# A change to a kernel

A Trainium2 kernel in raw Bass. Each change is traced through the code before it is run; then its result is given, and at the end why.

## The inputs

From the reference program:

~~~python
kernel_name = 'mk_prb_d1_jaxref_r8_bd8a87'
~~~

The reference program's inputs, by name, type and shape:

~~~text
L0_attn_x: float32 [8, 512, 128]
L0_attn_W1q: float32 [128, 128]
L0_attn_b1q: float32 [128]
L0_attn_W2q: float32 [128, 128]
L0_attn_b2q: float32 [128]
L0_attn_W1k: float32 [128, 128]
L0_attn_b1k: float32 [128]
L0_attn_W2k: float32 [128, 128]
L0_attn_b2k: float32 [128]
L0_attn_W1v: float32 [128, 128]
L0_attn_b1v: float32 [128]
L0_attn_W2v: float32 [128, 128]
L0_attn_b2v: float32 [128]
L0_attn_ln_w: float32 [128]
L0_attn_ln_b: float32 [128]
L0_ffn_Ws1: float32 [128, 512]
L0_ffn_bs1: float32 [512]
L0_ffn_Ws2: float32 [256, 128]
L0_ffn_bs2: float32 [128]
L0_ffn_We1: float32 [12, 128, 768]
L0_ffn_be1: float32 [12, 768]
L0_ffn_We2: float32 [12, 384, 128]
L0_ffn_be2: float32 [12, 128]
L0_ffn_Wr: float32 [128, 12]
L0_ffn_br: float32 [12]
~~~

## The kernel

This version passes the check below. Parts that the changes do not touch are left out, as marked.

~~~python
import concourse.bass as bass
from concourse import mybir
from contextlib import ExitStack
P = 128
BATCH, SEQ, D = 8, 512, 128
TOKENS = BATCH * SEQ
TPB = SEQ // P
TILES = TOKENS // P
E, TOP = 12, 2
HS, HR = 2 * D, 3 * D
CS, CR = HS // P, HR // P
SLOTS = 256
SUB = SLOTS // P
EXPERT_TILES = (TOP * TOKENS + E * (SLOTS - 1)) // SLOTS
ALL_SLOTS = EXPERT_TILES * SLOTS
SUBTILES = ALL_SLOTS // P
EPS = 1e-5
INV_SCALE = 1.0 / float(128 * 256) ** 0.5
INV_TAU = 1.0 / 1.5
MASKED = -3.0e38
ASSIGN = TOP * TILES
ET = E * TILES
PAIRS = BATCH // 2
E_PAIRS = EXPERT_TILES // 2
CHUNK = 8
INV_RING = 4
INV_STEPS = ASSIGN // CHUNK
RING = 2
WEIGHT_RING = 4
E_TURNS = (EXPERT_TILES - 2) // WEIGHT_RING
C_ID = 0
C_MASK = C_ID + P
C_BEFORE = C_MASK + SEQ
C_REV = C_BEFORE + P
C_TILE = C_REV + ET
C_IOTA = C_TILE + EXPERT_TILES * E
C_TOKEN = C_IOTA + P
C_ALL = C_TOKEN + ASSIGN
# ... lines 39 to 41 left out
B_ALL = B_S1 + 2 * CS
R_BR = 0
R_B2V = R_BR + E
R_LNW = R_B2V + D
R_LNB = R_LNW + D
R_BS2 = R_LNB + D
R_ALL = R_BS2 + D
W1_ALL = 2 * HR + 2 * CR
W2_ALL = CR * D + D
def block_kernel(nc, x, w1, w2, ws1, ws2, expert1, expert2, wr, consts, bias_cols, bias_rows, out):
    fp32, fp32r, fp16 = mybir.dt.float32, mybir.dt.float32r, mybir.dt.float16
    i32, u32 = mybir.dt.int32, mybir.dt.uint32
    ALU, ACT, AX = mybir.AluOpType, mybir.ActivationFunctionType, mybir.AxisListType
# ... lines 55 to 57 left out
    xn_rows = nc.dram_tensor("xn_rows", [TOKENS, D], fp32, kind="Internal").ap()
    slot_y = nc.dram_tensor("slot_y", [ALL_SLOTS, D], fp32, kind="Internal").ap()
# ... lines 60 to 64 left out
    with ctx:
        def sb(name, shape, dt=fp32):
            return ctx.enter_context(nc.sbuf_tensor(name, shape, dt))
        def sem(name):
            return ctx.enter_context(nc.semaphore(name))
        def sems(*names):
            return [sem(n) for n in names]
        x_all = sb("x_all", [P, TILES, D])
        xT_hi, xT_lo = sb("xT_hi", [P, TOKENS], fp32r), sb("xT_lo", [P, TOKENS], fp32r)
# ... lines 74 to 84 left out
        wr_sb = sb("wr_sb", [P, E])
        cst = sb("cst", [P, C_ALL])
        bcol = sb("bcol", [P, B_ALL])
# ... lines 88 to 93 left out
        before16, ones16, zeros16, iota16 = (sb(n, [P, P], fp16) for n in ("before16", "ones16", "zeros16", "iota16"))
        qbias = sb("qbias", [P, 1])
        lnb_bs2 = sb("lnb_bs2", [P, D])
        half_neg = sb("half_neg", [P, TILES])
        table_in = sb("table_in", [P, 1])
        x_stats = sb("x_stats", [P, TILES, 6])
        x_mean, x_rstd, x_shift = (sb(n, [P, TILES]) for n in ("x_mean", "x_rstd", "x_shift"))
        var_eps, diff = sb("var_eps", [P, TILES]), sb("diff", [P, TILES])
        xn_all = acc
        xnT_st = sb("xnT_st", [P, 2, SEQ])
        scratch = sb("scratch", [P, 9 * ET])
        lg, lg2, hit, total, cum, pos, ones_et = (scratch[:, n * ET:(n + 1) * ET] for n in range(7))
        picked = hit
        best = sb("best", [P, TOP, TILES])
        first = sb("first", [P, TILES])
        choice = scratch[:, 7 * ET:9 * ET].rearrange("p (k n) -> p k n", k=TOP)
        taken = sb("taken", [P, ET], fp16)
        cnt_f, tiles_f, tile_end, run_off = (sb(n, [P, E]) for n in ("cnt_f", "tiles_f", "tile_end", "run_off"))
        cnt_i, tiles_i = sb("cnt_i", [P, E], i32), sb("tiles_i", [P, E], i32)
        slot_f = sb("slot_f", [P, TOP, TILES])
        slot = sb("slot", [P, TOP, TILES], u32)
        ended = scratch[:, 2 * W1_ALL:2 * W1_ALL + EXPERT_TILES * E]
        owner_f = sb("owner_f", [P, EXPERT_TILES])
        owner = sb("owner", [P, EXPERT_TILES], i32)
        gap, ratio, denom = (sb(n, [P, TILES]) for n in ("gap", "ratio", "denom"))
        weight = sb("weight", [P, TOP, TILES])
        h_sb = sb("h_sb", [P, 2, SEQ])
        kT_st = h_sb
        gate_sb = sb("gate_sb", [P, 2, SEQ])
        sT = sb("sT", [P, 2, TPB, SEQ])
        act_sb = sT[:, 1, :, :].rearrange("p (u c) s -> p u c s", u=2)
        eact = sT[:, 0, 0:CR, :].rearrange("p c (u s) -> p u c s", u=2)
        slot_i, high_i, low_i = (sb(n, [P, ASSIGN], i32) for n in ("slot_i", "high_i", "low_i"))
        high, low16 = sb("high", [P, ASSIGN]), sb("low16", [P, ASSIGN], fp16)
        high_st, token_st = sb("high_st", [P, INV_RING, CHUNK]), sb("token_st", [P, INV_RING, CHUNK])
        low_hot = sT[:, 0, :, :].rearrange("p t s -> p (t s)").bitcast(fp16).rearrange(
            "p (n r) -> p n r", r=P)[:, 0:INV_RING * CHUNK, :].rearrange("p (u c) r -> p u c r", u=INV_RING)
        high_token = sT[:, 1, :, :].rearrange("p t s -> p (t s)").bitcast(fp16)[:, 0:INV_RING * CHUNK * SUBTILES].rearrange(
            "p (u c a) -> p u c a", u=INV_RING, a=SUBTILES)
        slot_token = sb("slot_token", [P, SUBTILES], u32)
        spare = sT[:, 1, :, :].rearrange("p t s -> p (t s)")
        e1_sb = [scratch[:, 0:W1_ALL], scratch[:, W1_ALL:2 * W1_ALL], spare[:, 2 * W2_ALL:2 * W2_ALL + W1_ALL],
                 cst[:, C_BEFORE:C_BEFORE + W1_ALL]]
        e1_hi, e1_lo = sb("e1_hi", [P, 2, 2 * HR], fp32r), sb("e1_lo", [P, 2, 2 * HR], fp32r)
        eb1 = sb("eb1", [P, 2, 2 * CR])
        e2_sb = [xnT_st[:, 0, :], xnT_st[:, 1, :], spare[:, 0:W2_ALL], spare[:, W2_ALL:2 * W2_ALL]]
        idx_st = sb("idx_st", [P, 2, SUB], u32)
        xs_sb = sb("xs_sb", [P, 2, SUB, D])
        xsT_hi, xsT_lo = sb("xsT_hi", [P, 2, SLOTS], fp32r), sb("xsT_lo", [P, 2, SLOTS], fp32r)
        egate = gate_sb[:, :, 0:SLOTS]
        ys_sb = h_sb[:, 1, :].rearrange("p (u s d) -> p u s d", u=2, d=D)
        o_stats = sb("o_stats", [P, 2 * TPB, 6])
        o_mean, o_rstd, o_shift, o_var_eps, o_diff = (sb(n, [P, 2 * TPB]) for n in ("o_mean", "o_rstd", "o_shift", "o_var_eps", "o_diff"))
        y_st = scratch[:, 0:2 * TOP * SEQ].rearrange("p (u k t d) -> p u k t d", u=2, k=TOP, d=D)
        bank = [ctx.enter_context(nc.psum_tensor(f"bank{i}", [P, 512], fp32)) for i in range(8)]
        const_in, bias_in, w1_in, w_in = sems("const_in", "bias_in", "w1_in", "w_in")
        x_in = [sem(f"x_in{q}") for q in range(4)]
        set_up, cast, w_high, w_low = sems("set_up", "cast", "w_high", "w_low")
        a_stat, a_step, a_var, a_rstd, a_shift = sems("a_stat", "a_step", "a_var", "a_rstd", "a_shift")
        a_xn, a_xn_act, a_tr, a_st, a_hi, a_lo, a_lg = sems("a_xn", "a_xn_act", "a_tr", "a_st", "a_hi", "a_lo", "a_lg")
        kept = sem("kept")
        b_h, b_gelu, b_o, b_evac = sems("b_h", "b_gelu", "b_o", "b_evac")
        r_step, r_taken, r_rank, r_slot, r_split, r_owner, r_gap, r_exp = sems(
            "r_step", "r_taken", "r_rank", "r_slot", "r_split", "r_owner", "r_gap", "r_exp")
        i_st, i_high, i_mm, i_done, i_map = sems("i_st", "i_high", "i_mm", "i_done", "i_map")
        e_x, e_st = (sems(f"{n}0", f"{n}1") for n in ("e_x", "e_st"))
# ... lines 160 to 167 left out
        f_weight, f_scaled, f_w, f_y0, f_y1, f_res, stored = sems(
            "f_weight", "f_scaled", "f_w", "f_y0", "f_y1", "f_res", "stored")
        B_ITEMS, D_ITEMS = 3 * BATCH, CS * BATCH
        def expert_tile(i, n):
            return WEIGHT_RING * i + n, n % WEIGHT_RING, i + n // WEIGHT_RING, WEIGHT_RING // 2 * i + n // 2
        SCORE_BANKS = (2, 3, 6, 7)
        SIDE_PAIRS = TILES // 2
        QT = TILES // 4
        HALF = TILES // 2
        block = ctx.enter_context(nc.Block())
        @block.sync
        def _(sp):
            for s in e_st:
                sp.sem_inc(s, 16)
            for q in range(4):
                sp.dma_start(x_all[:, q * QT:(q + 1) * QT, :], x_tiled[:, q * QT:(q + 1) * QT, :]).then_inc(x_in[q], 16)
            sp.dma_start(cst[:, :], consts).then_inc(const_in, 16)
            sp.dma_start(wr_sb[:, :], wr).then_inc(bias_in, 16)
            sp.dma_start(brow[:, :], bias_rows).then_inc(bias_in, 16)
            sp.dma_start(bcol[:, :], bias_cols).then_inc(bias_in, 16)
            for n in range(3):
                sp.dma_start(w1_sb[:, n * D:(n + 1) * D], w1[n]).then_inc(w1_in, 16)
# ... lines 190 to 197 left out
            def owner_rows(j):
                return ds(sp.value_load(owner[0:1, ds(j, 1)], min_val=0, max_val=E - 1) * P, P)
            def load_first(t):
                j, k, _, _ = t
                rows = owner_rows(j)
                if not (isinstance(j, int) and j < WEIGHT_RING):
                    sp.wait_ge(e_wlo, CR * (j - 1))
                    sp.sem_inc(wait_holder, 1)
                sp.dma_start(e1_sb[k], expert1_rows[rows, :]).then_inc(e_w1[k], 16)
            def load_second(t):
                j, k, _, _ = t
                rows = owner_rows(j)
                if not (isinstance(j, int) and j < WEIGHT_RING):
                    sp.wait_ge(e_yev, j - 1)
                    sp.sem_inc(wait_holder, 1)
                sp.dma_start(e2_sb[k], expert2_rows[rows, :]).then_inc(e_w2[k], 16)
            def store(t):
                j, k, _, _ = t
                sp.wait_ge(e_yev, j + 1 + RING)
                sp.dma_start(slot_y_tiled[:, ds(j * SUB, SUB), :], ys_sb[:, k % 2, :, :]).then_inc(e_st[k % 2], 16)
            sp.wait_ge(r_owner, 1)
            sp.wait_ge(r_slot, 1)
            for n in range(2):
                load_first(expert_tile(0, n))
            sp.wait_ge(a_lo, BATCH)
            sp.wait_ge(a_lg, BATCH)
            for n in range(2):
                load_second(expert_tile(0, n))
            sp.wait_ge(i_map, 1)
            for n in range(2, WEIGHT_RING):
                load_first(expert_tile(0, n))
                load_second(expert_tile(0, n))
            TURNS = (EXPERT_TILES - WEIGHT_RING) // WEIGHT_RING
            with sp.Fori(0, TURNS) as i:
                for n in range(WEIGHT_RING):
                    load_first(expert_tile(i, n + WEIGHT_RING))
                    store(expert_tile(i, n))
                    load_second(expert_tile(i, n + WEIGHT_RING))
            for n in range(WEIGHT_RING * TURNS, EXPERT_TILES):
# ... lines 237 to 240 left out
            def store_sums(b):
                sp.dma_start(out_tiled[:, ds(b * TPB, TPB), :], acc[:, ds(b * TPB, TPB), :]).then_inc(stored, 16)
            with sp.Fori(0, BATCH - 1) as b:
                sp.wait_ge(f_res, b + 1)
                store_sums(b)
            sp.wait_ge(f_y1, BATCH)
            store_sums(BATCH - 1)
            sp.wait_ge(stored, 16 * BATCH)
        @block.gpsimd
        def _(pool):
            nc.gpsimd.memset(half_neg[:, :], -0.5).then_inc(set_up, 1)
            nc.gpsimd.memset(ones16[:, :], 1.0).then_inc(set_up, 1)
            nc.gpsimd.memset(zeros16[:, :], 0.0).then_inc(set_up, 1)
            nc.gpsimd.memset(ones_et[:, :], 1.0).then_inc(set_up, 1)
            pool.wait_ge(set_up, 4)
            def a_root(q):
                at = slice(q * QT, (q + 1) * QT)
                pool.wait_ge(a_var, q + 1)
                nc.gpsimd.tensor_tensor(x_rstd[:, at], var_eps[:, at], half_neg[:, at], ALU.pow).then_inc(a_rstd, 1)
            def a_low(b):
                pool.wait_ge(a_hi, b + 1)
                at = slice(b * SEQ, (b + 1) * SEQ)
                nc.gpsimd.tensor_tensor(xT_lo[:, at], xnT_st[:, b % 2, :], xT_hi[:, at].bitcast(fp32), ALU.subtract).then_inc(a_lo, 1)
            a_root(0)
            a_root(1)
            a_low(0)
            a_root(2)
            a_low(1)
            a_low(2)
            a_root(3)
            for b in range(3, BATCH):
                a_low(b)
            pool.wait_ge(w_high, 1)
            nc.gpsimd.tensor_tensor(w1_lo[:, :], w1_sb[:, :], w1_hi[:, :].bitcast(fp32), ALU.subtract).then_inc(w_low, 1)
            pool.wait_ge(w_high, 3)
            nc.gpsimd.tensor_tensor(ws1_lo[:, :], ws1_sb[:, :], ws1_hi[:, :].bitcast(fp32), ALU.subtract).then_inc(w_low, 1)
            def gather_rows(j, u):
                pool.wait_ge(e_tr, j + 1)
                nc.gpsimd.tensor_copy(idx_st[:, u, :], slot_token[:, ds(j * SUB, SUB)]).then_inc(e_idx, 1)
                pool.wait_ge(e_idx, j + 1)
                pool.sem_inc(wait_holder, 1)
                for s in range(SUB):
                    nc.gpsimd.indirect_dma_start(xs_sb[:, u, s, :], None, xn_rows,
                                                 bass.IndirectOffsetOnAxis(ap=idx_st[:, u, s:s + 1], axis=0)).then_inc(e_x[u], 16)
            def prepare(i):
                at = ds(2 * i, 2)
                nc.gpsimd.tensor_tensor(acc[:, at, :], x_all[:, at, :], lnb_bs2[:, :].unsqueeze(1).to_broadcast([P, 2, D]),
                                        ALU.add).then_inc(e_side, 1)
                nc.gpsimd.tensor_tensor(v_all[:, at, :], v_all[:, at, :],
                                        brow[:, R_B2V:R_B2V + D].unsqueeze(1).to_broadcast([P, 2, D]), ALU.add).then_inc(e_side, 1)
            pool.wait_ge(i_map, 1)
            pool.wait_ge(kept, 16 * 4)
# ... lines 293 to 303 left out
            for b in range(BATCH):
                if b >= 2:
                    pool.wait_ge(f_y1, b - 1)
                for k in range(TOP):
                    for t in range(TPB):
# ... lines 309 to 311 left out
                        if b % 2 == 1 and (k, t) == (0, 2):
                            pool.wait_ge(c_var, b // 2 + 1)
                            nc.gpsimd.tensor_tensor(o_rstd[:, :], o_var_eps[:, :], half_neg[:, 0:2 * TPB], ALU.pow).then_inc(c_rstd, 1)
        @block.scalar
        def _(act):
            for s in (b_gelu, b_evac, e_xhi, e_gate, c_on, d_gate):
                act.sem_inc(s, RING)
            def a_normal(b):
                t = b * TPB + TPB - 1
                act.wait_ge(a_shift, t // QT + 1)
                nc.scalar.activation(xn_all[:, t, :], x_all[:, t, :], ACT.Identity, bias=x_shift[:, t:t + 1],
                                     scale=x_rstd[:, t:t + 1]).then_inc(a_xn_act, 1)
            def a_out(b):
                act.wait_ge(a_tr, b + 1)
                if b >= 2:
                    act.wait_ge(a_lg, b - 1)
                    act.wait_ge(a_lo, b - 1)
                nc.scalar.activation(xnT_st[:, b % 2, :], bank[4 + b % 2][:, :], ACT.Copy).then_inc(a_st, 1)
                nc.scalar.activation(xT_hi[:, b * SEQ:(b + 1) * SEQ], bank[4 + b % 2][:, :], ACT.Copy).then_inc(a_hi, 1)
            a_normal(0)
            a_normal(1)
            for b in range(BATCH - 2):
                a_normal(b + 2)
                a_out(b)
            act.wait_ge(w1_in, 16 * 3)
            nc.scalar.activation(w1_hi[:, :], w1_sb[:, :], ACT.Copy).then_inc(w_high, 1)
            for b in range(BATCH - 2, BATCH):
                a_out(b)
            act.wait_ge(bias_in, 48)
            nc.scalar.mul(qbias[:, :], bcol[:, B_2:B_2 + 1], INV_SCALE).then_inc(w_high, 1)
            act.wait_ge(w_in, 16 * 5)
            nc.scalar.activation(ws1_hi[:, :], ws1_sb[:, :], ACT.Copy).then_inc(w_high, 1)
            act.wait_ge(w_high, 3)
            def gelu(m, n, h):
                act.wait_ge(b_h, m + 1)
                act.wait_ge(b_o, m + 1)
                nc.scalar.activation(h_sb[:, h, :], bank[h][:, :], ACT.Gelu, bias=bcol[:, B_1 + n:B_1 + n + 1]).then_inc(b_gelu, 1)
            def evac(m, b, n, h):
                act.wait_ge(b_o, m + 1 + RING)
                if n == 0:
                    nc.scalar.activation(qT_all[:, ds(b * SEQ, SEQ)], bank[2 + h][:, :], ACT.Identity,
                                         bias=qbias[:, :], scale=INV_SCALE).then_inc(b_evac, 1)
                elif n == 1:
                    nc.scalar.activation(kT_all[:, ds(b * SEQ, SEQ)], bank[2 + h][:, :], ACT.Identity,
                                         bias=bcol[:, B_2 + 1:B_2 + 2]).then_inc(b_evac, 1)
                else:
                    nc.scalar.activation(v_all[:, ds(b * TPB, TPB), :],
                                         bank[2 + h][:, :].rearrange("p (t d) -> p t d", d=D), ACT.Copy).then_inc(b_evac, 1)
            def qkv_pair(i):
                for k in range(6):
                    gelu(6 * i + k, k % 3, k % 2)
                    if k:
                        evac(6 * i + k - 1, 2 * i + (k - 1) // 3, (k - 1) % 3, (k - 1) % 2)
                evac(6 * i + 5, 2 * i + 1, 2, 1)
# ... lines 366 to 368 left out
            def weight_high(t, c):
                j, k, use, _ = t
                if c == 0:
                    act.wait_ge(e_w1[k], 16 * use + 16)
                at = slice(c * 2 * P, (c + 1) * 2 * P)
                nc.scalar.activation(e1_hi[:, k % 2, at], e1_sb[k][:, at], ACT.Copy).then_inc(e_whi, 1)
            def rows_high(t):
                j, u = t[0], t[1] % 2
                act.wait_ge(e_tr, j + 1 + RING)
                nc.scalar.activation(xsT_hi[:, u, :], bank[2 + u][:, 0:SLOTS], ACT.Copy).then_inc(e_xhi, 1)
            def expert_gates(t, after):
                j, u = t[0], t[1] % 2
                for c in range(CR):
                    m = CR * j + c
                    g = (CR * u + c) % 2
                    act.wait_ge(e_g, m + 1)
                    act.wait_ge(e_act, m + 1)
                    nc.scalar.activation(egate[:, g, :], bank[4 + g][:, 0:SLOTS], ACT.Gelu,
                                         bias=eb1[:, u, CR + c:CR + c + 1]).then_inc(e_gate, 1)
                    if after:
                        if c == 1:
                            rows_high(after)
                        weight_high(after, c)
            act.wait_ge(r_gap, 1)
            nc.scalar.activation(ratio[:, :], gap[:, :], ACT.Exp, scale=INV_TAU).then_inc(r_exp, 1)
            for c in range(CR):
                weight_high(expert_tile(0, 0), c)
            qkv_pair(PAIRS - 1)
            rows_high(expert_tile(0, 0))
            expert_gates(expert_tile(0, 0), expert_tile(0, 1))
            with act.Fori(0, E_TURNS) as i:
                for n in range(1, 1 + WEIGHT_RING):
                    expert_gates(expert_tile(i, n), expert_tile(i, n + 1))
            for n in range(1 + WEIGHT_RING * E_TURNS, EXPERT_TILES):
                expert_gates(expert_tile(0, n), expert_tile(0, n + 1) if n + 1 < EXPERT_TILES else None)
            def scale_rows(b, u, turn, k):
                act.wait_ge(gathered[u][k], 16 * TPB * turn + 16 * TPB)
                for t in range(TPB):
                    last = nc.scalar.activation(y_st[:, u, k, t, :], y_st[:, u, k, t, :], ACT.Copy,
                                                scale=weight[:, k, ds(b * TPB + t, 1)])
                last.then_inc(f_scaled, 1)
            def keys(b, u):
                act.wait_ge(c_o, b + 1)
                nc.scalar.activation(kT_st[:, u, :], kT_all[:, ds(b * SEQ, SEQ)], ACT.Copy).then_inc(c_k, 1)
            def shared_gate(i, k):
                m = 2 * CS * i + k
                c = k % CS
                act.wait_ge(d_g, m + 1)
                act.wait_ge(d_act, m + 1)
                nc.scalar.activation(gate_sb[:, k % 2, :], bank[4 + k % 2][:, :], ACT.Gelu,
                                     bias=bcol[:, B_S1 + CS + c:B_S1 + CS + c + 1]).then_inc(d_gate, 1)
            def attention_rows(i, u):
                act.wait_ge(c_shift, i + 1)
                for t in range(TPB):
                    s = u * TPB + t
                    last = nc.scalar.activation(on_all[:, ds((2 * i + u) * TPB + t, 1), :].rearrange("p a d -> p (a d)"),
                                                bank[u][:, t * D:(t + 1) * D], ACT.Identity,
                                                bias=o_shift[:, s:s + 1], scale=o_rstd[:, s:s + 1])
                last.then_inc(c_on, 1)
            def tail_turn(i, first, last):
                if not first:
                    for k in range(TOP):
                        scale_rows(2 * i - 1, 1, i - 1, k)
                shared_gate(i, 0)
                if not last:
                    keys(2 * i + 2, 0)
                    keys(2 * i + 3, 1)
                shared_gate(i, 1)
                scale_rows(2 * i, 0, i, 0)
                shared_gate(i, 2)
                scale_rows(2 * i, 0, i, 1)
                shared_gate(i, 3)
                attention_rows(i, 0)
                attention_rows(i, 1)
            act.wait_ge(f_weight, 1)
            act.wait_ge(e_side, 2 * SIDE_PAIRS)
            keys(0, 0)
            act.wait_ge(e_st[0], 16 * (EXPERT_TILES - E_PAIRS) + 16)
            act.wait_ge(e_st[1], 16 * E_PAIRS + 16)
            keys(1, 1)
            tail_turn(0, True, False)
# ... lines 450 to 455 left out
        def _(dve):
            steps = [0]
            def step(ins):
                steps[0] += 1
                ins.then_inc(r_step, 1)
                dve.wait_ge(r_step, steps[0])
            def moments(stats, mean, var, dif, counter, base, made):
                even, odd = stats[:, :, 1], stats[:, :, 4]
                nc.vector.tensor_tensor(mean, even, odd, ALU.add).then_inc(counter, 1)
                nc.vector.tensor_tensor(dif, even, odd, ALU.subtract).then_inc(counter, 1)
                nc.vector.tensor_tensor(var, stats[:, :, 2], stats[:, :, 5], ALU.add).then_inc(counter, 1)
                dve.wait_ge(counter, base + 3)
                nc.vector.tensor_tensor(dif, dif, dif, ALU.mult).then_inc(counter, 1)
                nc.vector.tensor_scalar(var, var, 1.0 / D, EPS, ALU.mult, ALU.add).then_inc(counter, 1)
                nc.vector.tensor_scalar(mean, mean, 0.5, None, ALU.mult).then_inc(counter, 1)
                dve.wait_ge(counter, base + 6)
                nc.vector.scalar_tensor_tensor(var, dif, 0.25, var, ALU.mult, ALU.add).then_inc(made, 1)
            for s in (e_act, e_xlo, e_yev, c_mask, d_act, d_acc):
                dve.sem_inc(s, RING)
            dve.sem_inc(e_wlo, RING * CR)
            def a_stats(q):
                dve.wait_ge(x_in[q], 16)
                for t in range(q * QT, (q + 1) * QT):
                    last = nc.vector.bn_stats(x_stats[:, t, :], x_all[:, t, :])
                last.then_inc(a_stat, 1)
                dve.wait_ge(a_stat, q + 1)
                at = slice(q * QT, (q + 1) * QT)
                moments(x_stats[:, at, :], x_mean[:, at], var_eps[:, at], diff[:, at], a_step, 6 * q, a_var)
            def a_normal(q):
                at = slice(q * QT, (q + 1) * QT)
                dve.wait_ge(a_rstd, q + 1)
                nc.vector.scalar_tensor_tensor(x_shift[:, at], x_mean[:, at], -1.0, x_rstd[:, at], ALU.mult, ALU.mult).then_inc(a_shift, 1)
                for b in (2 * q, 2 * q + 1):
                    for t in range(b * TPB, (b + 1) * TPB - 1):
                        last = nc.vector.tensor_scalar(xn_all[:, t, :], x_all[:, t, :], x_mean[:, t:t + 1], x_rstd[:, t:t + 1],
                                                       ALU.subtract, ALU.mult)
                    last.then_inc(a_xn, 1)
# ... lines 493 to 503 left out
            nc.vector.tensor_copy(iota16[:, :], cst[:, C_IOTA:C_IOTA + P]).then_inc(cast, 1)
            nc.vector.tensor_tensor(lnb_bs2[:, :], brow[:, R_LNB:R_LNB + D], brow[:, R_BS2:R_BS2 + D], ALU.add).then_inc(cast, 1)
            def et(ap):
                return ap.rearrange("p (e t) -> p e t", t=TILES)
            def te(ap):
                return ap.rearrange("p (e t) -> p t e", t=TILES)
            def over_e(ap):
                return ap.unsqueeze(1).to_broadcast([P, E, TILES])
            def over_t(ap):
                return ap.unsqueeze(2).to_broadcast([P, E, TILES])
            dve.wait_ge(a_lg, BATCH)
            step(nc.vector.tensor_tensor(et(lg[:, :]), bank[6][:, 0:ET].rearrange("p (t e) -> p e t", e=E),
                                         over_t(brow[:, R_BR:R_BR + E]), ALU.add))
            src = lg
            for k in range(TOP):
# ... lines 519 to 523 left out
                if k == 0:
                    step(nc.vector.scalar_tensor_tensor(lg2[:, :], choice[:, 0, :], MASKED, lg[:, :], ALU.mult, ALU.add))
                    src = lg2
            nc.vector.tensor_tensor(taken[:, :], choice[:, 0, :], choice[:, 1, :], ALU.add).then_inc(r_taken, 1)
            nc.vector.tensor_tensor(gap[:, :], best[:, 1, :], best[:, 0, :], ALU.subtract).then_inc(r_gap, 1)
            dve.wait_ge(set_up, 4)
            dve.wait_ge(r_rank, 2)
            step(nc.vector.tensor_copy(total[:, :], bank[7][:, 0:ET]))
# ... lines 532 to 544 left out
            step(nc.vector.tensor_reduce(owner_f[:, :], ended[:, :].rearrange("p (j e) -> p j e", e=E), AX.X, ALU.add))
            nc.vector.tensor_scalar(owner[:, :], owner_f[:, :], float(E - 1), None, ALU.min).then_inc(r_owner, 1)
            step(nc.vector.tensor_tensor(pos[:, :], total[:, :], bank[6][:, 0:ET], ALU.add))
            step(nc.vector.tensor_tensor(et(pos[:, :]), et(pos[:, :]), over_t(run_off[:, :]), ALU.add))
# ... lines 549 to 552 left out
            step(nc.vector.tensor_copy(slot_i[:, :], slots))
            nc.vector.tensor_scalar(low_i[:, :], slot_i[:, :], P - 1, None, ALU.bitwise_and).then_inc(r_step, 1)
            step(nc.vector.tensor_scalar(high_i[:, :], slot_i[:, :], P.bit_length() - 1, None, ALU.arith_shift_right))
            steps[0] += 1
            dve.wait_ge(r_step, steps[0])
            nc.vector.tensor_copy(low16[:, :], low_i[:, :]).then_inc(r_split, 1)
            nc.vector.tensor_copy(high[:, :], high_i[:, :]).then_inc(r_split, 1)
            nc.vector.tensor_copy(slot[:, :, :], slot_f[:, :, :]).then_inc(r_slot, 1)
            dve.wait_ge(r_split, 2)
            with dve.Fori(0, INV_STEPS // INV_RING) as i:
                for u in range(INV_RING):
                    q = INV_RING * i + u
                    dve.wait_ge(i_mm, q + 1)
                    nc.vector.tensor_copy(high_st[:, u, :], high[:, ds(q * CHUNK, CHUNK)]).then_inc(i_st, 1)
                    nc.vector.tensor_copy(token_st[:, u, :], token[:, ds(q * CHUNK, CHUNK)]).then_inc(i_st, 1)
                    nc.vector.tensor_tensor(low_hot[:, u, :, :], iota16[:, :].unsqueeze(1).to_broadcast([P, CHUNK, P]),
                                            low16[:, ds(q * CHUNK, CHUNK)].unsqueeze(2).to_broadcast([P, CHUNK, P]),
                                            ALU.is_equal)
                    dve.wait_ge(i_st, 2 * q + 2)
                    for c in range(CHUNK):
                        last = nc.vector.tensor_scalar(high_token[:, u, c, :], iota16[:, 0:SUBTILES], high_st[:, u, c:c + 1],
                                                       token_st[:, u, c:c + 1], ALU.is_equal, ALU.mult)
                    last.then_inc(i_high, 1)
            dve.wait_ge(i_done, 1)
            nc.vector.tensor_scalar(slot_token[:, :], bank[4][:, 0:SUBTILES], float(TOKENS // 2), None, ALU.add).then_inc(i_map, 1)
            dve.wait_ge(r_exp, 1)
            step(nc.vector.tensor_scalar(denom[:, :], ratio[:, :], 1.0, None, ALU.add))
            step(nc.vector.reciprocal(weight[:, 0, :], denom[:, :]))
            nc.vector.tensor_tensor(weight[:, 1, :], ratio[:, :], weight[:, 0, :], ALU.mult).then_inc(f_weight, 1)
            def weight_low(t, c):
                j, k, use, _ = t
                if c == 0:
                    dve.wait_ge(e_w1[k], 16 * use + 16)
                    nc.vector.tensor_copy(eb1[:, k % 2, :], e1_sb[k][:, 2 * HR:W1_ALL])
                dve.wait_ge(e_whi, CR * j + c + 1)
                at = slice(c * 2 * P, (c + 1) * 2 * P)
                nc.vector.tensor_tensor(e1_lo[:, k % 2, at], e1_sb[k][:, at], e1_hi[:, k % 2, at].bitcast(fp32),
                                        ALU.subtract).then_inc(e_wlo, 1)
            def rows_low(t):
                j, u = t[0], t[1] % 2
                dve.wait_ge(e_xhi, j + 1 + RING)
                nc.vector.tensor_tensor(xsT_lo[:, u, :], bank[2 + u][:, 0:SLOTS], xsT_hi[:, u, :].bitcast(fp32),
                                        ALU.subtract).then_inc(e_xlo, 1)
            def expert_act(t, after):
                j, u = t[0], t[1] % 2
                for c in range(CR):
# ... lines 599 to 602 left out
                    nc.vector.scalar_tensor_tensor(eact[:, u, c, :], bank[6 + g][:, 0:SLOTS], eb1[:, u, c:c + 1],
                                                   egate[:, g, :], ALU.add, ALU.mult).then_inc(e_act, 1)
                    if after:
                        if c == 0:
# ... lines 607 to 610 left out
            def expert_rows(t):
                j, k, _, pair = t
                u = k % 2
                dve.wait_ge(e_y, j + 1 + RING)
                dve.wait_ge(e_st[u], 16 * pair + 16)
                for s in range(SUB):
                    last = nc.vector.tensor_tensor(ys_sb[:, u, s, :], bank[u][:, s * D:(s + 1) * D], e2_sb[k][:, CR * D:W2_ALL], ALU.add)
                last.then_inc(e_yev, 1)
# ... lines 619 to 630 left out
            def scores_out(i, k):
                u, j = k // TPB, k % TPB
                w = SEQ - j * P
                dve.wait_ge(c_s, 2 * TPB * i + k + 1)
                nc.vector.tensor_tensor(sT[:, u, j, 0:w], bank[SCORE_BANKS[k % 4]][:, 0:w], mask[:, 0:w], ALU.mult).then_inc(c_mask, 1)
            def row_stats(b, u):
                dve.wait_ge(c_o, b + 1 + RING)
                for t in range(TPB):
                    last = nc.vector.bn_stats(o_stats[:, u * TPB + t, :], bank[u][:, t * D:(t + 1) * D])
                last.then_inc(c_stat, 1)
            def shared_act(i, k):
                m = 2 * CS * i + k
                c = k % CS
                dve.wait_ge(d_a, m + 1)
                dve.wait_ge(d_gate, m + 1 + RING)
                if c == 0:
                    dve.wait_ge(d_y, 2 * i + k // CS + 1)
                nc.vector.scalar_tensor_tensor(act_sb[:, k // CS, c, :], bank[6 + k % 2][:, :], bcol[:, B_S1 + c:B_S1 + c + 1],
                                               gate_sb[:, k % 2, :], ALU.add, ALU.mult).then_inc(d_act, 1)
            def add_attention(b, before_experts=False):
                at = ds(b * TPB, TPB)
                dve.wait_ge(c_on, b + 1 + RING)
                nc.vector.tensor_tensor(on_all[:, at, :], on_all[:, at, :],
                                        brow[:, R_LNW:R_LNW + D].unsqueeze(1).to_broadcast([P, TPB, D]), ALU.mult).then_inc(f_w, 1)
                dve.wait_ge(f_w, b + 1)
                if not before_experts:
                    dve.wait_ge(f_y1, b + 1)
                dve.wait_ge(d_acc, b + 1 + RING)
                nc.vector.tensor_tensor(acc[:, at, :], acc[:, at, :], on_all[:, at, :], ALU.add).then_inc(f_res, 1)
            def add_shared(b, u):
                at = ds(b * TPB, TPB)
                dve.wait_ge(d_y, b + 1 + RING)
                if u == 0:
                    dve.wait_ge(f_y1, b + 1)
                nc.vector.tensor_tensor(acc[:, at, :], acc[:, at, :], bank[2 + u][:, :].rearrange("p (t d) -> p t d", d=D),
                                        ALU.add).then_inc(d_acc, 1)
            def add_experts(b, u, last=False):
                at = ds(b * TPB, TPB)
                if last:
                    dve.wait_ge(f_res, b + 1)
                elif u == 1:
                    dve.wait_ge(d_acc, b + 1 + RING)
                for k, done in enumerate((f_y0, f_y1)):
                    dve.wait_ge(f_scaled, TOP * b + k + 1)
                    if k == 1:
                        dve.wait_ge(f_y0, b + 1)
                    nc.vector.tensor_tensor(acc[:, at, :], acc[:, at, :], y_st[:, u, k, :, :], ALU.add).then_inc(done, 1)
            def tail_turn(i, first):
                for k in range(2 * TPB):
                    scores_out(i, k)
                if not first:
                    add_attention(2 * i - 2)
                row_stats(2 * i, 0)
                if not first:
                    add_experts(2 * i - 1, 1)
                row_stats(2 * i + 1, 1)
                dve.wait_ge(c_stat, 2 * i + 2)
                moments(o_stats[:, :, :], o_mean[:, :], o_var_eps[:, :], o_diff[:, :], c_step, 6 * i, c_var)
                shared_act(i, 0)
                shared_act(i, 1)
                dve.wait_ge(c_rstd, i + 1)
                nc.vector.scalar_tensor_tensor(o_shift[:, :], o_mean[:, :], -1.0, o_rstd[:, :], ALU.mult, ALU.mult).then_inc(c_shift, 1)
                shared_act(i, 2)
                shared_act(i, 3)
                add_experts(2 * i, 0)
                add_shared(2 * i, 0)
                add_shared(2 * i + 1, 1)
                if not first:
                    add_attention(2 * i - 1)
            dve.wait_ge(e_side, 2 * SIDE_PAIRS)
            tail_turn(0, True)
            with dve.Fori(1, PAIRS) as i:
                tail_turn(i, False)
            add_attention(BATCH - 2)
            add_attention(BATCH - 1, True)
            add_experts(BATCH - 1, 1, True)
        @block.tensor
        def _(pe):
            mm = nc.tensor.matmul
            for s in (b_o, e_tr, e_y, c_o, d_y):
                pe.sem_inc(s, RING)
            pe.sem_inc(i_mm, INV_RING)
            def split_mm(dst, w_high, w_low, x_high, x_low):
                mm(dst, w_high, x_high, start=True, stop=False)
                mm(dst, w_high, x_low, start=False, stop=False)
                return mm(dst, w_low, x_high, start=False, stop=True)
            pe.wait_ge(const_in, 16)
            pe.wait_ge(bias_in, 48)
            def logits(b):
                pe.wait_ge(a_st, b + 1)
                for t in range(TPB):
                    last = mm(bank[6][:, (b * TPB + t) * E:(b * TPB + t + 1) * E], xnT_st[:, b % 2, t * P:(t + 1) * P], wr_sb[:, :],
                              start=True, stop=True)
                last.then_inc(a_lg, 1)
            for b in range(BATCH):
                pe.wait_ge(a_xn, b + 1)
                pe.wait_ge(a_xn_act, b + 1)
                if b >= 2:
                    pe.wait_ge(a_hi, b - 1)
                for t in range(TPB):
                    last = nc.tensor.transpose(bank[4 + b % 2][:, t * P:(t + 1) * P], xn_all[:, b * TPB + t, :], ident)
                last.then_inc(a_tr, 1)
                if b:
                    logits(b - 1)
            logits(BATCH - 1)
            def hidden(m, b, n, h):
                pe.wait_ge(b_gelu, m + 1)
                split_mm(bank[h][:, :], w1_hi[:, n * D:(n + 1) * D], w1_lo[:, n * D:(n + 1) * D],
                         xT_hi[:, ds(b * SEQ, SEQ)], xT_lo[:, ds(b * SEQ, SEQ)]).then_inc(b_h, 1)
            def second(m, n, h):
                pe.wait_ge(b_gelu, m + 1 + RING)
                pe.wait_ge(b_evac, m + 1)
                if n < 2:
                    mm(bank[2 + h][:, :], w2_sb[:, n, :], h_sb[:, h, :], start=True, stop=True).then_inc(b_o, 1)
                else:
                    for t in range(TPB):
                        last = mm(bank[2 + h][:, t * D:(t + 1) * D], h_sb[:, h, t * P:(t + 1) * P], w2_sb[:, n, :],
                                  start=True, stop=True)
                    last.then_inc(b_o, 1)
            def qkv_pair(i, between=None):
                for k in range(6):
                    hidden(6 * i + k, 2 * i + k // 3, k % 3, k % 2)
                    if k:
                        second(6 * i + k - 1, (k - 1) % 3, (k - 1) % 2)
                    if between:
                        between(i, k)
                second(6 * i + 5, 2, 1)
            def ranks(i, k):
                if k == 4:
                    pe.wait_ge(r_taken, 1)
                    pe.wait_ge(cast, 2)
                    pe.wait_ge(set_up, 4)
                    mm(bank[6][:, 0:ET], before16[:, :], taken[:, :], start=True, stop=True).then_inc(r_rank, 1)
                    mm(bank[7][:, 0:ET], ones16[:, :], taken[:, :], start=True, stop=True).then_inc(r_rank, 1)
            def invert(i, k):
                if k < INV_RING:
                    pe.wait_ge(i_high, INV_RING * (i - INV_FROM) + k + 1)
                    for c in range(CHUNK):
                        last = mm(bank[4][:, 0:SUBTILES], low_hot[:, k, c, :], high_token[:, k, c, :], start=False, stop=False)
                    last.then_inc(i_mm, 1)
            pe.wait_ge(w_low, 1)
            pe.wait_ge(a_lo, BATCH)
            INV_FROM = PAIRS - INV_STEPS // INV_RING
            qkv_pair(0, ranks)
            for i in range(1, INV_FROM):
                qkv_pair(i)
            mm(bank[4][:, 0:SUBTILES], zeros16[:, :], zeros16[:, 0:SUBTILES], start=True, stop=False)
            with pe.Fori(INV_FROM, PAIRS) as i:
                qkv_pair(i, invert)
            mm(bank[4][:, 0:SUBTILES], zeros16[:, :], zeros16[:, 0:SUBTILES], start=False, stop=True).then_inc(i_done, 1)
            def slot_transposes(t):
                j, k, _, pair = t
                u = k % 2
                pe.wait_ge(e_x[u], 16 * SUB * pair + 16 * SUB)
                pe.wait_ge(e_xlo, j + 1)
                for s in range(SUB):
                    last = nc.tensor.transpose(bank[2 + u][:, s * P:(s + 1) * P], xs_sb[:, u, s, :], ident)
                last.then_inc(e_tr, 1)
            def expert_up(t, c):
# ... lines 790 to 796 left out
                at = slice((2 * c + 1) * P, (2 * c + 2) * P)
                split_mm(bank[4 + g][:, 0:SLOTS], e1_hi[:, u, at], e1_lo[:, u, at], xsT_hi[:, u, :], xsT_lo[:, u, :]).then_inc(e_g, 1)
                pe.wait_ge(e_act, m + 1)
                at = slice(2 * c * P, (2 * c + 1) * P)
                split_mm(bank[6 + g][:, 0:SLOTS], e1_hi[:, u, at], e1_lo[:, u, at], xsT_hi[:, u, :], xsT_lo[:, u, :]).then_inc(e_a, 1)
            def expert_down(t, c):
                j, k, use, _ = t
                u = k % 2
                if c == 0:
                    pe.wait_ge(e_w2[k], 16 * use + 16)
                    pe.wait_ge(e_yev, j + 1)
                pe.wait_ge(e_act, CR * j + c + 1 + RING)
                for s in range(SUB):
                    last = mm(bank[u][:, s * D:(s + 1) * D], eact[:, u, c, s * P:(s + 1) * P], e2_sb[k][:, c * D:(c + 1) * D],
                              start=(c == 0 and s == 0), stop=(c == CR - 1 and s == SUB - 1))
                if c == CR - 1:
                    last.then_inc(e_y, 1)
            def expert(t, before, after):
                for c in range(CR):
                    expert_up(t, c)
                    if c == 1 and after:
                        slot_transposes(after)
                    if before:
                        expert_down(before, c)
# ... lines 821 to 832 left out
            def scores(i, k):
# ... lines 834 to 843 left out
                mm(bank[SCORE_BANKS[k % 4]][:, 0:SEQ - j * P], kT_st[:, u, j * P:(j + 1) * P],
                   qT_all[:, ds(b * SEQ + j * P, SEQ - j * P)], start=True, stop=True).then_inc(c_s, 1)
            def attend(i, u):
                b = 2 * i + u
                pe.wait_ge(c_mask, 2 * TPB * i + TPB * (u + 1) + RING)
                pe.wait_ge(c_on, b + 1)
                for t in range(TPB):
                    for j in range(t + 1):
                        last = mm(bank[u][:, t * D:(t + 1) * D], sT[:, u, j, (t - j) * P:(t - j + 1) * P],
                                  v_all[:, ds(b * TPB + j, 1), :].rearrange("p a d -> p (a d)"), start=(j == 0), stop=(j == t))
                last.then_inc(c_o, 1)
            def shared_up(i, k):
                m = 2 * CS * i + k
                c = k % CS
                at = ds((2 * i + k // CS) * SEQ, SEQ)
                pe.wait_ge(d_gate, m + 1)
                cols = slice(HS + c * P, HS + (c + 1) * P)
                split_mm(bank[4 + k % 2][:, :], ws1_hi[:, cols], ws1_lo[:, cols], xT_hi[:, at], xT_lo[:, at]).then_inc(d_g, 1)
                pe.wait_ge(d_act, m + 1)
                cols = slice(c * P, (c + 1) * P)
                split_mm(bank[6 + k % 2][:, :], ws1_hi[:, cols], ws1_lo[:, cols], xT_hi[:, at], xT_lo[:, at]).then_inc(d_a, 1)
            def shared_down(i, u):
                pe.wait_ge(d_act, 2 * CS * i + CS * (u + 1) + RING)
                pe.wait_ge(c_mask, 2 * TPB * (i + 1) + RING)
                for t in range(TPB):
                    for c in range(CS):
                        last = mm(bank[2 + u][:, t * D:(t + 1) * D], act_sb[:, u, c, t * P:(t + 1) * P], ws2_sb[:, c, :],
                                  start=(c == 0), stop=(c == CS - 1))
                last.then_inc(d_y, 1)
# ... lines 873 to 885 left out
def kernel(**inputs):
# ... lines 887 to 889 left out
    def a(name):
        return np.ascontiguousarray(inputs["L0_" + name])
# ... lines 892 to 900 left out
    c[:, C_TOKEN:C_ALL] = np.tile(np.arange(TILES), TOP)[None, :] * P + row - TOKENS // 2
# ... lines 902 to 915 left out
    args = [nc.dram_tensor(f"in_{n}", v.shape, mybir.dt.from_np(v.dtype), kind="ExternalInput").ap() for n, v in arrays.items()]
    out = nc.dram_tensor("out_0", (BATCH, SEQ, D), mybir.dt.float32, kind="ExternalOutput").ap()
# ... lines 918 to 921 left out
~~~

## The check

Each version is built for the chip and then run in the instruction-level simulator with its race detector on. The run must end, and the outputs must be finite and agree with the reference within bounds. A version can fail by a data race, a semaphore race, a deadlock, NaN or inf, wrong values, a read of memory that it has not written, or a refusal by the build. The simulator fills memory that was never written with NaN and refuses most reads of bytes that still belong to an earlier tile. The race detector takes semaphore waits and drains, with what follows from them, as order. Queue order serves between TensorE's matmuls and transposes, except in the row-tile case below; on another engine it does not order a compute instruction's write after an earlier compute instruction's read, whatever the distance. It also counts as data races, when nothing orders them, two engines on one PSUM bank and 32-partition quadrant, reads included; two matmuls from different row tiles of one tiling mode into one bank and quadrant; and two Pool instructions in which different Q7 cores both read or both write the same 16 partitions, the cores being counted from each operand's start partition. A wait on an engine's compute instruction covers its earlier compute instructions. Most reads of SBUF or PSUM bytes last written under another tensor's name are refused, padding included.

## Change 1, to the kernel above

~~~diff
--- before.py
+++ after.py
@@ -23,6 +23,7 @@
 PAIRS = BATCH // 2
 E_PAIRS = EXPERT_TILES // 2
 CHUNK = 8
+WARM = 48
 INV_RING = 4
 INV_STEPS = ASSIGN // CHUNK
 RING = 2
@@ -100,7 +101,6 @@
         x_mean, x_rstd, x_shift = (sb(n, [P, TILES]) for n in ("x_mean", "x_rstd", "x_shift"))
         var_eps, diff = sb("var_eps", [P, TILES]), sb("diff", [P, TILES])
         xn_all = acc
-        xnT_st = sb("xnT_st", [P, 2, SEQ])
         scratch = sb("scratch", [P, 9 * ET])
         lg, lg2, hit, total, cum, pos, ones_et = (scratch[:, n * ET:(n + 1) * ET] for n in range(7))
         picked = hit
@@ -121,6 +121,7 @@
         kT_st = h_sb
         gate_sb = sb("gate_sb", [P, 2, SEQ])
         sT = sb("sT", [P, 2, TPB, SEQ])
+        xnT = [sT[:, b // TPB, b % TPB, :] for b in range(BATCH)]
         act_sb = sT[:, 1, :, :].rearrange("p (u c) s -> p u c s", u=2)
         eact = sT[:, 0, 0:CR, :].rearrange("p c (u s) -> p u c s", u=2)
         slot_i, high_i, low_i = (sb(n, [P, ASSIGN], i32) for n in ("slot_i", "high_i", "low_i"))
@@ -136,7 +137,8 @@
                  cst[:, C_BEFORE:C_BEFORE + W1_ALL]]
         e1_hi, e1_lo = sb("e1_hi", [P, 2, 2 * HR], fp32r), sb("e1_lo", [P, 2, 2 * HR], fp32r)
         eb1 = sb("eb1", [P, 2, 2 * CR])
-        e2_sb = [xnT_st[:, 0, :], xnT_st[:, 1, :], spare[:, 0:W2_ALL], spare[:, W2_ALL:2 * W2_ALL]]
+        e2_first = sb("e2_first", [P, 2, W2_ALL])
+        e2_sb = [e2_first[:, 0, :], e2_first[:, 1, :], spare[:, 0:W2_ALL], spare[:, W2_ALL:2 * W2_ALL]]
         idx_st = sb("idx_st", [P, 2, SUB], u32)
         xs_sb = sb("xs_sb", [P, 2, SUB, D])
         xsT_hi, xsT_lo = sb("xsT_hi", [P, 2, SLOTS], fp32r), sb("xsT_lo", [P, 2, SLOTS], fp32r)
@@ -219,11 +221,10 @@
             sp.wait_ge(r_slot, 1)
             for n in range(2):
                 load_first(expert_tile(0, n))
-            sp.wait_ge(a_lo, BATCH)
-            sp.wait_ge(a_lg, BATCH)
             for n in range(2):
                 load_second(expert_tile(0, n))
             sp.wait_ge(i_map, 1)
+            sp.wait_ge(e_x[0], 16 * SUB)
             for n in range(2, WEIGHT_RING):
                 load_first(expert_tile(0, n))
                 load_second(expert_tile(0, n))
@@ -260,18 +261,19 @@
             def a_low(b):
                 pool.wait_ge(a_hi, b + 1)
                 at = slice(b * SEQ, (b + 1) * SEQ)
-                nc.gpsimd.tensor_tensor(xT_lo[:, at], xnT_st[:, b % 2, :], xT_hi[:, at].bitcast(fp32), ALU.subtract).then_inc(a_lo, 1)
+                nc.gpsimd.tensor_tensor(xT_lo[:, at], xnT[b], xT_hi[:, at].bitcast(fp32), ALU.subtract).then_inc(a_lo, 1)
             a_root(0)
             a_root(1)
             a_low(0)
             a_root(2)
             a_low(1)
-            a_low(2)
             a_root(3)
-            for b in range(3, BATCH):
+            for b in range(2, BATCH - 2):
                 a_low(b)
             pool.wait_ge(w_high, 1)
             nc.gpsimd.tensor_tensor(w1_lo[:, :], w1_sb[:, :], w1_hi[:, :].bitcast(fp32), ALU.subtract).then_inc(w_low, 1)
+            for b in range(BATCH - 2, BATCH):
+                a_low(b)
             pool.wait_ge(w_high, 3)
             nc.gpsimd.tensor_tensor(ws1_lo[:, :], ws1_sb[:, :], ws1_hi[:, :].bitcast(fp32), ALU.subtract).then_inc(w_low, 1)
             def gather_rows(j, u):
@@ -323,19 +325,18 @@
                                      scale=x_rstd[:, t:t + 1]).then_inc(a_xn_act, 1)
             def a_out(b):
                 act.wait_ge(a_tr, b + 1)
-                if b >= 2:
-                    act.wait_ge(a_lg, b - 1)
-                    act.wait_ge(a_lo, b - 1)
-                nc.scalar.activation(xnT_st[:, b % 2, :], bank[4 + b % 2][:, :], ACT.Copy).then_inc(a_st, 1)
+                nc.scalar.activation(xnT[b], bank[4 + b % 2][:, :], ACT.Copy).then_inc(a_st, 1)
                 nc.scalar.activation(xT_hi[:, b * SEQ:(b + 1) * SEQ], bank[4 + b % 2][:, :], ACT.Copy).then_inc(a_hi, 1)
             a_normal(0)
             a_normal(1)
-            for b in range(BATCH - 2):
+            for b in range(BATCH - 4):
                 a_normal(b + 2)
                 a_out(b)
             act.wait_ge(w1_in, 16 * 3)
             nc.scalar.activation(w1_hi[:, :], w1_sb[:, :], ACT.Copy).then_inc(w_high, 1)
-            for b in range(BATCH - 2, BATCH):
+            for b in range(BATCH - 4, BATCH):
+                if b + 2 < BATCH:
+                    a_normal(b + 2)
                 a_out(b)
             act.wait_ge(bias_in, 48)
             nc.scalar.mul(qbias[:, :], bcol[:, B_2:B_2 + 1], INV_SCALE).then_inc(w_high, 1)
@@ -389,11 +390,12 @@
                         if c == 1:
                             rows_high(after)
                         weight_high(after, c)
-            act.wait_ge(r_gap, 1)
-            nc.scalar.activation(ratio[:, :], gap[:, :], ACT.Exp, scale=INV_TAU).then_inc(r_exp, 1)
             for c in range(CR):
                 weight_high(expert_tile(0, 0), c)
             qkv_pair(PAIRS - 1)
+            act.wait_ge(r_gap, 1)
+            nc.scalar.activation(ratio[:, :], gap[:, :], ACT.Exp, scale=INV_TAU).then_inc(r_exp, 1)
+            nc.scalar.activation(table_in[:, :], bcol[:, 0:1], ACT.Gelu)
             rows_high(expert_tile(0, 0))
             expert_gates(expert_tile(0, 0), expert_tile(0, 1))
             with act.Fori(0, E_TURNS) as i:
@@ -575,10 +577,6 @@
                     last.then_inc(i_high, 1)
             dve.wait_ge(i_done, 1)
             nc.vector.tensor_scalar(slot_token[:, :], bank[4][:, 0:SUBTILES], float(TOKENS // 2), None, ALU.add).then_inc(i_map, 1)
-            dve.wait_ge(r_exp, 1)
-            step(nc.vector.tensor_scalar(denom[:, :], ratio[:, :], 1.0, None, ALU.add))
-            step(nc.vector.reciprocal(weight[:, 0, :], denom[:, :]))
-            nc.vector.tensor_tensor(weight[:, 1, :], ratio[:, :], weight[:, 0, :], ALU.mult).then_inc(f_weight, 1)
             def weight_low(t, c):
                 j, k, use, _ = t
                 if c == 0:
@@ -697,6 +695,10 @@
                 add_shared(2 * i + 1, 1)
                 if not first:
                     add_attention(2 * i - 1)
+            dve.wait_ge(r_exp, 1)
+            step(nc.vector.tensor_scalar(denom[:, :], ratio[:, :], 1.0, None, ALU.add))
+            step(nc.vector.reciprocal(weight[:, 0, :], denom[:, :]))
+            nc.vector.tensor_tensor(weight[:, 1, :], ratio[:, :], weight[:, 0, :], ALU.mult).then_inc(f_weight, 1)
             dve.wait_ge(e_side, 2 * SIDE_PAIRS)
             tail_turn(0, True)
             with dve.Fori(1, PAIRS) as i:
@@ -714,12 +716,16 @@
                 mm(dst, w_high, x_high, start=True, stop=False)
                 mm(dst, w_high, x_low, start=False, stop=False)
                 return mm(dst, w_low, x_high, start=False, stop=True)
+            pe.wait_ge(set_up, 3)
+            pe.wait_ge(x_in[1], 16)
+            for _ in range(WARM):
+                mm(bank[7][:, 0:P], zeros16[:, :], zeros16[:, :], start=True, stop=True)
             pe.wait_ge(const_in, 16)
             pe.wait_ge(bias_in, 48)
             def logits(b):
                 pe.wait_ge(a_st, b + 1)
                 for t in range(TPB):
-                    last = mm(bank[6][:, (b * TPB + t) * E:(b * TPB + t + 1) * E], xnT_st[:, b % 2, t * P:(t + 1) * P], wr_sb[:, :],
+                    last = mm(bank[6][:, (b * TPB + t) * E:(b * TPB + t + 1) * E], xnT[b][:, t * P:(t + 1) * P], wr_sb[:, :],
                               start=True, stop=True)
                 last.then_inc(a_lg, 1)
             for b in range(BATCH):
@@ -735,6 +741,8 @@
             logits(BATCH - 1)
             def hidden(m, b, n, h):
                 pe.wait_ge(b_gelu, m + 1)
+                if n == 0:
+                    pe.wait_ge(a_lo, b + 1)
                 split_mm(bank[h][:, :], w1_hi[:, n * D:(n + 1) * D], w1_lo[:, n * D:(n + 1) * D],
                          xT_hi[:, ds(b * SEQ, SEQ)], xT_lo[:, ds(b * SEQ, SEQ)]).then_inc(b_h, 1)
             def second(m, n, h):
@@ -756,7 +764,7 @@
                         between(i, k)
                 second(6 * i + 5, 2, 1)
             def ranks(i, k):
-                if k == 4:
+                if k == RANKS_AT:
                     pe.wait_ge(r_taken, 1)
                     pe.wait_ge(cast, 2)
                     pe.wait_ge(set_up, 4)
@@ -769,7 +777,7 @@
                         last = mm(bank[4][:, 0:SUBTILES], low_hot[:, k, c, :], high_token[:, k, c, :], start=False, stop=False)
                     last.then_inc(i_mm, 1)
             pe.wait_ge(w_low, 1)
-            pe.wait_ge(a_lo, BATCH)
+            RANKS_AT = 3
             INV_FROM = PAIRS - INV_STEPS // INV_RING
             qkv_pair(0, ranks)
             for i in range(1, INV_FROM):
~~~

### Trace

1. The hunks in order:
   - `WARM = 48` is a new constant.
   - `xnT_st` is deleted. `xnT[b]` becomes `sT[:, b // TPB, b % TPB, :]`, which fills all of `sT`.
   - `e2_first` backs `e2_sb[0]` and `e2_sb[1]`.
   - SP drops its waits on `a_lo` and `a_lg` and gains one on `e_x[0]`.
   - Pool reads `xnT[b]`. The order becomes a_low 0, 1, 2..5, then `w1_lo`, then a_low 6, 7.
   - ACT `a_out` loses its waits on `a_lg` and `a_lo`. `w1_hi` comes after `a_out(3)`.
   - ACT `Exp` moves after the last `qkv_pair`, and a `Gelu` into `table_in` follows it.
   - DVE's weight computation moves to just before the tail.
   - PE gets warm-up matmuls in bank 7, `logits` reads `xnT[b]`, `hidden` waits on `a_lo` per batch, ranks move from k=4 to k=3, and the `a_lo >= 8` wait before `qkv_pair(0)` is gone.

2. Space. `xnT_st` took 2·512·4 = 4096 bytes. `W2_ALL` = 3·128 + 128 = 512, so `e2_first` takes 4096 bytes. The total does not change.

3. Warm-up. `set_up >= 3` covers the first three Pool memsets, `zeros16` among them. The operands are fp16 [128,128] and the output is 128 fp32 columns of bank 7. The next use of bank 7 is the PE `ones16` matmul, with `start=True`, on the same engine. DVE reads it only after `r_rank >= 2`. This is sound.

4. ACT and PE start-up: can they block each other? ACT issues a_normal 0..5 with a_out 0..3, then `w1_hi`, then a_normal(6), a_out(4), a_normal(7), a_out(5), a_out(6), a_out(7). PE's transpose of batch 4 needs `a_xn_act >= 5` and `a_hi >= 3`, both already available. Pool's a_low(5) needs `a_hi >= 6`, and ACT reaches that without any Pool wait beyond `set_up`, which is from the start of Pool's stream, and `a_rstd`, whose a_root(3) precedes a_low(2). Pool then needs `w_high >= 1`, which waits only on a DMA. There is no cycle.

5. Removed ACT waits. They protected the two-slot `xnT_st`. Each batch now has its own slot, written once, so no slot is rewritten by `a_out`. `logits(b)` waits `a_st >= b+1`, and a_low(b) waits `a_hi >= b+1`, which covers the earlier ACT copy. These reads are initialised, and under the name `sT`.

6. PE `hidden`. For n=0 it waits `a_lo >= b+1`, and n=1, 2 follow in queue order. First pair: b=0 needs 1, b=1 needs 2. Pair 2: 5 and 6. Pair 3: 7 and 8. The lower half and, through a_low's wait, the high half are present. Banks 4 and 5 were last read by ACT in `a_out(6)` and `a_out(7)`. Bank 4's zeroing comes after `b_gelu` waits met by gelus that follow those on ACT, so that is closed.

7. Who else writes `sT` while `xnT` is still live? `low_hot` is 32·128 fp16 = 8192 bytes, all of `sT[:, 0]`, hence xnT[0..3]. For `high_token`, `EXPERT_TILES` = (8192 + 12·255)//256 = 11252//256 = 43 and `SUBTILES` = 86. It spans 4·8·86·2 = 5504 bytes of `sT[:, 1]`. xnT[4] is at bytes 0..2047 of that half, xnT[5] at 2048..4095, xnT[6] at 4096..6143 and xnT[7] at 6144..8191. So `high_token` overlaps xnT[6] in bytes 4096..5503. Per ring slot it is 1376 bytes: u=2 is 2752..4127 and u=3 is 4128..5503. Both touch xnT[6].

8. Readers of xnT[6] are PE `logits(6)` and Pool a_low(6). DVE waits `a_lg >= BATCH`, which closes the PE reader. For the Pool reader the question is which DVE wait follows a_low(6).
   - `dve.wait_ge(r_rank, 2)` comes from PE after `pe.wait_ge(w_low, 1)` and hidden batches 0 and 1 (`a_lo >= 1`, `>= 2`). `w_low = 1` is attached to `w1_lo`, which stands after a_low(0..5) and before `for b in range(BATCH - 2, BATCH)`. So it covers xnT[0..5] and not xnT[6].
   - ACT's gelus wait on `b_h` and `b_o`, both from PE, and on ACT's own `w_high`. None of those ahead of `r_rank` follows from a_low(6).
   - `set_up >= 4` is from the start of Pool's stream.

9. The inversion loop by hand. PE starts `i_mm` at `INV_RING` = 4. At i=0 DVE waits `i_mm >= 1`, 2, 3, 4 for u=0..3, all met with no invert matmul. `i_st` is DVE's own counter. DVE therefore writes `high_token[:, 2, 7, :]` and `high_token[:, 3, ...]` with only the waits of step 8 behind it. At i=1, u=3 it waits `i_mm >= 8`, from PE's pair 2, which waited `a_lo` 5 and 6. Even the last trip does not follow from `a_lo >= 7`. The first `a_lo >= 7` is in PE's pair 3.

10. The old form had PE wait `a_lo >= BATCH` before `qkv_pair(0)`, so `r_rank` implied every a_low. That wait is gone and the Pool order now places a_low(6) beyond `w_low = 1`. The DVE lines partly left out (493-503, 519-523, 532-544, 549-552) could hold another wait. The old kernel had no use for an `a_lo` wait on DVE, and the diff adds none.

11. For xnT[7], `high_token` stops at 5504, below 6144. SP's loads into `spare` wait `i_map`, which follows `i_done` after pair 3 and its `a_lo >= 8`. That is ordered. xnT[0..3] under `low_hot` are ordered by `w_low = 1` and `a_lg`.

12. `load_second` for n=0, 1 writes only `e2_first`, which nothing used earlier, so dropping `a_lo` and `a_lg` is harmless. The `e_x[0] >= 32` wait comes from Pool gathers after `i_map`. Those need rows and slots, not these loads, as far as the printed lines show.

13. Weight move. `r_exp` comes from ACT after pair 3. ACT asks for `f_weight` only after the expert gates, and DVE computes it after the expert work. `gap` and `ratio` have their own storage. The `step` count continues in order. `table_in` is its own [P,1] tensor, and `bcol` is loaded. This holds.

14. Weighing. In time, a_low(6) probably ends well before DVE reaches the inversion loop, so values would likely be right and no hang is seen. The detector, however, takes order between engines only from waits and drains, with what follows from them, and Pool's read of xnT[6] against DVE's write of `high_token` at u=2 and u=3 has none on the printed lines. The forecast is a data race in SBUF on `sT[:, 1]`, bytes 4096..5503, first met in the first inversion trip. Only an unseen DVE wait would overturn it.

Verdict before the run: it fails with a data race (chance of passing: 13 in 100).

### Result

The version failed with a data race.

~~~text
RaceCondition: Single-core race (core 0)
WRITE(sT) without proper synchronization with prior op READ(sT) which is Pool instruction #21, but this WRITE is only synchronized with Pool instructions through #20.
Prior Instruction I-615 :  PL TensorTensor wait:S[a_hi]>=7 out=[dt.float32r@xT_lo_set+3072:[[4096, 128], [1, 512]]] in=[dt.float32@sT_set+3072:[[4096, 128], [1, 512]], dt.float32@xT_hi_set+3072:[[4096, 128], [1, 512]]] op=AluOpType.subtract  update:S[a_lo]++1
Current Instruction I-1980 : DVE TensorScalarPtr out=[dt.float16@sT_set+6074:[[8192, 128], [1, 86]]] in=[dt.float16@iota16_set:[[128, 128], [1, 86]], dt.float32@high_st_set+23:[[32, 128], [1, 1]], dt.float32@token_st_set+23:[[32, 128], [1, 1]]] op0=AluOpType.is_equal reverse0=False op1=AluOpType.mult reverse1=False apply_transpose=False is_tensor_scalar_addr=False is_scalar_tensor_tensor=False is_tensor_tensor_scan=False negate_second_output=False  update:S[i_high]++1
~~~

## Trying a fix

Steps 7 to 10 found it. Pool #21 (I-615, `a_hi`>=7, offset 3072) is a_low(6) reading xnT[6]; I-1980 writes `high_token` u=2, c=7, since 6074 - 4096 = 23·86. DVE follows Pool only through #20, `w1_lo`. DVE needs a wait on `a_lo` before its first `high_token` write.

~~~diff
--- before.py
+++ after.py
@@ -562,4 +562,5 @@
             nc.vector.tensor_copy(slot[:, :, :], slot_f[:, :, :]).then_inc(r_slot, 1)
             dve.wait_ge(r_split, 2)
+            dve.wait_ge(a_lo, BATCH)
             with dve.Fori(0, INV_STEPS // INV_RING) as i:
                 for u in range(INV_RING):
~~~

With `a_lo` at 8 every Pool read of `xnT` precedes both writers into `sT`, `low_hot` and `high_token`. All eight increments are counted, so no semaphore race is added. a_low(6) and a_low(7) need only ACT's copies and the `w1` load, neither of which waits for the inversion, so no cycle arises. The remaining risk is a second fault behind this one, such as the moved weight lines, the new `Gelu` or left-out lines; it looks small. Chance of passing: 88 in 100.

The patched version passed the check.

The run confirms, for the simulator only since the patched version was not run on a chip, that the wait cures the fault. It asks slightly more than needed: "before its first `high_token` write" is too early, since u=0 and u=1 stay within `xnT[4]` and `xnT[5]`, and `a_lo` at 7 already covers `xnT[6]`. DVE gives up overlapping the loop's start with `a_low(6)` and `a_low(7)`.

## Why change 1 failed

The deciding rule is the check's: on different engines, only semaphore waits and drains, with what follows from them, give order. Before the change, PE's `a_lo >= BATCH` before `qkv_pair(0)` stood ahead of `r_rank`, so DVE followed every `a_low`; besides, `xnT_st` shared no storage with `high_token`.

The Trainium skill's overview ("Trainium Architecture — The Big Picture") also calls unsynchronised access by independent engines a real hazard. On a chip an early write would corrupt `xT_lo`; whether the timing ever allows it is not run.

The trace in hindsight. The forecast was right. Steps 7 to 9 decided it, and they hold: the overlap of `high_token` with `xnT[6]`, the reach of `w_low >= 1`, and the four `i_mm` waits of the first trip, met from the start. Step 10 left open whether unprinted DVE lines hold another wait; the result settles that nothing there covers `a_low(6)`. The pass of the patched version settles, for the simulator, what step 12 left open about unprinted lines. The likely harmless timing in step 14 remains not run.

To carry over. When a staging buffer is moved into storage that a later phase reuses, or a broad wait is split into per-batch waits, check for each reader that the later writer's waits cover its last read of the bytes to be overwritten, including readers moved behind the increment relied on.
